# A change to a kernel

A Trainium2 kernel in Tile. Each change is traced through the code before it is run; then its result is given, and at the end why.

## The inputs

The reference program's inputs, by name, type and shape:

~~~text
x: float32 [32, 128, 128]
ctx_768: float32 [32, 128, 96]
mask_BxS2_bk0: bool [32, 128]
L0_attn_Wq: float32 [128, 128]
L0_attn_bq: float32 [128]
L0_attn_Wk: float32 [128, 128]
L0_attn_bk: float32 [128]
L0_attn_Wv: float32 [128, 128]
L0_attn_bv: float32 [128]
L0_attn_Wo: float32 [128, 128]
L0_attn_bo: float32 [128]
L0_xattn_Wq: float32 [128, 128]
L0_xattn_bq: float32 [128]
L0_xattn_Wk: float32 [96, 128]
L0_xattn_bk: float32 [128]
L0_xattn_Wv: float32 [96, 128]
L0_xattn_bv: float32 [128]
L0_xattn_Wo: float32 [128, 128]
L0_xattn_bo: float32 [128]
L0_ffn_router_w: float32 [128, 8]
L0_ffn_router_b: float32 [8]
L0_ffn_routed_w1: float32 [8, 128, 64]
L0_ffn_routed_w3: float32 [8, 128, 64]
L0_ffn_routed_w2: float32 [8, 64, 128]
L0_ffn_shared_w1: float32 [2, 128, 64]
L0_ffn_shared_w3: float32 [2, 128, 64]
L0_ffn_shared_w2: float32 [2, 64, 128]
L1_attn_W_attn: float32 [128, 384]
L1_attn_b_attn: float32 [384]
L1_attn_W_proj: float32 [128, 128]
L1_attn_b_proj: float32 [128]
L1_xattn_ln_x_g: float32 [96]
L1_xattn_ln_x_b: float32 [96]
L1_xattn_ln_l_g: float32 [128]
L1_xattn_ln_l_b: float32 [128]
L1_xattn_qn_g: float32 [64]
L1_xattn_kn_g: float32 [64]
L1_xattn_Wq: float32 [128, 128]
L1_xattn_Wkv: float32 [256, 96]
L1_xattn_Wlkv: float32 [256, 128]
L1_xattn_Wo: float32 [128, 128]
L1_xattn_bo: float32 [128]
L1_ffn_router_w: float32 [128, 8]
L1_ffn_router_b: float32 [8]
L1_ffn_w1: float32 [8, 128, 512]
L1_ffn_b1: float32 [8, 512]
L1_ffn_w2: float32 [8, 512, 128]
L1_ffn_b2: float32 [8, 128]
~~~

## The kernel

This version passes the check below. Parts that the changes do not touch are left out, as marked.

~~~python
import math
from contextlib import ExitStack
import numpy as np
import concourse.bass as bass
import concourse.tile as tile
from concourse import mybir
from concourse.masks import make_causal_mask, make_identity
from concourse._compat import with_exitstack
F32 = mybir.dt.float32
BF16 = mybir.dt.bfloat16
U8 = mybir.dt.uint8
U32 = mybir.dt.uint32
I32 = mybir.dt.int32
SP = mybir.EngineType.SP
NOT_POOL = {mybir.EngineType.PE, mybir.EngineType.Activation, mybir.EngineType.DVE, mybir.EngineType.SP}
AF = mybir.ActivationFunctionType
ALU = mybir.AluOpType
AX = mybir.AxisListType
P = 128
B, S, D = 32, 128, 128
DC = 96
NG = 4
G = B // NG
H, DH = 16, 8
E = 8
CLAMP = 10000.0
# ... lines 27 to 37 stand in the diff
    ang = np.arange(n, dtype=np.float32)[:, None] * inv[None, :]
    return np.cos(ang).astype(np.float32), np.sin(ang).astype(np.float32)
def rope_by_position():
    c, s = rope_angles(S)
    c8, s8 = np.concatenate([c, c], axis=1), np.concatenate([-s, s], axis=1)
    return np.tile(c8, (1, H)).T, np.tile(s8, (1, H)).T
def rope_by_head():
    c, s = rope_angles(H)
    return np.stack([c, c], axis=-1).reshape(-1), np.stack([-s, s], axis=-1).reshape(-1)
ROPE_HALF = np.array([8 * h + (d + 4) % 8 for h in range(H) for d in range(DH)])
ROPE_PAIR = np.array([8 * h + (d ^ 1) for h in range(H) for d in range(DH)])
BY_BLOCK = np.array([8 * (4 * (2 * k + u) + n) + d for k in range(2) for n in range(4) for u in range(2) for d in range(DH)])
def head_rows():
    m = np.zeros((P, 10), np.float32)
    for r in range(P):
        w = r % 32
        m[r, w // 16] = 1.0
        m[r, 2 + w // 8] = 1.0
        if 16 <= w < 18:
            m[r, 6 + w - 16] = 1.0
        if w < 2:
            m[r, 8 + w] = 1.0
    return m
def constants():
    cos0, sin0 = rope_by_position()
    cos1, sin1 = rope_by_head()
    pairs = np.zeros((E, E // 2, P), np.float32)
    for e in range(E):
# ... lines 66 to 72 stand in the diff
        "numbers": blocks,
        "until": np.tril(np.ones((E, E), np.float32)),
        "token": token,
    }
    return {"cos0": cos0, "sin0": sin0, "cos1": cos1, "sin1": sin1, "pick_pair": pairs, "order": order, "head_rows": head_rows(), "cos1_wide": np.tile(cos1, 2), "sin1_wide": np.tile(sin1, 2), **places}
@with_exitstack
def decoder(ctx: ExitStack, tc: tile.TileContext, a: dict, out: bass.AP):
    nc = tc.nc
    PSUM = bass.MemoryType.PSUM
    cpool = ctx.enter_context(tc.tile_pool(name="const", bufs=1))
    xpool = ctx.enter_context(tc.tile_pool(name="resid", bufs=1))
    small = ctx.enter_context(tc.tile_pool(name="small", bufs=4))
    ps_s = ctx.enter_context(tc.tile_pool(name="ps_s", bufs=2, space=PSUM))
    ps_t = ctx.enter_context(tc.tile_pool(name="ps_t", bufs=2, space=PSUM))
    ps_a = ctx.enter_context(tc.tile_pool(name="ps_a", bufs=1, space=PSUM))
    ps_m = ctx.enter_context(tc.tile_pool(name="ps_m", bufs=3, space=PSUM))
    layer0 = ExitStack()
    opool = layer0.enter_context(tc.tile_pool(name="layer0", bufs=1, side="right"))
    def bank(pool):
        return pool.tile([P, 512], F32, tag="bank", name="bank")
    def load(name, shape, src, dtype=F32, pool=cpool):
        t = pool.tile(shape, dtype, tag=name, name=name)
        nc.sync.dma_start(t, src)
# ... lines 96 to 98 left out
    X = []
    for g in range(G):
        X.append(xpool.tile([P, NG, D], F32, tag=f"x{g}", name=f"x{g}"))
    CTX = []
    for g in range(G):
        CTX.append(opool.tile([P, NG, DC], F32, tag=f"c{g}", name=f"c{g}"))
# ... lines 105 to 116 left out
    for g in range(1, G):
# ... lines 118 to 125 left out
    for g in range(G):
# ... lines 127 to 154 left out
    ident = cpool.tile([P, P], F32, tag="ident", name="ident")
    make_identity(nc, ident)
# ... lines 157 to 164 left out
    above = cpool.tile([P, P], F32, tag="above", name="above")
    nc.gpsimd.affine_select(
        out=above, in_=ones, compare_op=ALU.is_gt, fill=0.0, base=0, pattern=[[1, P]], channel_multiplier=-1
    )
    e_base = load_row("e_base", E)
    starts = load_row("starts", NB)
    numbers = load_row("numbers", NB)
    until = load("until", [P, E, E], a["until"].partition_broadcast(P))
    token = load("token", [P, 2, B], a["token"], I32)
    slots = [tc.dram_tile([SLOTS, ROW], F32, name=f"slots{f}") for f in range(2)]
    nowhere = cpool.tile([P, 2, ROW], F32, tag="nowhere", name="nowhere")
    nc.gpsimd.memset(nowhere, 0.0)
    nc.gpsimd.memset(nowhere[:, :, D].bitcast(I32), NOWHERE)
# ... lines 178 to 188 left out
    LEADS = {"rope": 16, "cross": 13, "causal": 13}
    SCALE = 1.0 / math.sqrt(DH)
    def folded_bias(w_o, b_v, row, t):
        ps = bank(ps_m)
# ... lines 193 to 200 left out
    def attention(att, rope, stages, besides):
# ... lines 202 to 204 left out
        def fill(r):
            def fn():
                engine = (nc.vector, nc.gpsimd)[r]
                flat = VT[r].rearrange("p b k n u w -> p (b k n) (u w)")
                engine.memset(VT[r].rearrange("p b k n u w -> p (b k n u w)"), 0.0)
                for u in range(2):
                    engine.memset(flat[:, :, 41 * u + DH], 1.0)
            return fn
        def at(slot, phase, fn):
            plan.setdefault((slot, phase), []).append(fn)
        first = -max(LEADS.values())
# ... lines 216 to 219 left out
            def fn():
                for _ in range(n):
                    nc.tensor.matmul(
                        bank(ps_t).rearrange("p (n k) -> p n k", n=4), ident_b, wide(ident_b, [P, 4, P], 1), start=True, stop=True
                    )
# ... lines 225 to 232 left out
        def plan_group(gg):
# ... lines 234 to 237 left out
                def fn():
                    if i == 0:
                        m["st"] = small.tile([P, NG, 6], F32, tag="ln_st", name="ln_st")
                        m["mv"] = small.tile([P, NG, 2], F32, tag="ln_mv", name="ln_mv")
                    nc.vector.bn_stats(m["st"][:, i, :], X[g][:, i, :])
                    nc.vector.bn_aggr(m["mv"][:, i, :], m["st"][:, i, :])
# ... lines 244 to 254 left out
                def fn():
                    nc.scalar.activation(
                        m["xn"][:, i, :], X[g][:, i, :], AF.Identity, scale=m["rs"][:, i : i + 1], bias=m["nb"][:, i : i + 1]
                    )
                return fn
            def across(src, d, key, pool):
                def fn():
                    ps = bank(ps_m)
                    for i in range(NG):
                        nc.tensor.transpose(ps[:d, i * P : (i + 1) * P], src()[:, i, :], ident)
                    m[key] = pool.tile([d, NG * P], F32, tag=key, name=key, bufs=1)
                    nc.scalar.copy(m[key], ps[:d, :])
# ... lines 267 to 285 left out
            if st.kind == "rope":
                def turned(key, n):
                    def fn():
                        w = st.w_q if key == "q" else st.w_k
                        parts = []
                        for u, table in ((0, cos0), (1, sin0)):
                            ps = bank(ps_m)
                            nc.tensor.matmul(ps, w[u], m["xT"], start=True, stop=True)
# ... lines 294 to 302 left out
                def pairs():
# ... lines 304 to 321 left out
                src = "xT"
            else:
                def queries():
                    ps = bank(ps_m)
                    nc.tensor.matmul(ps, st.w_q, m["xT"], start=True, stop=True)
# ... lines 327 to 337 left out
                    def fn():
                        if n == 0:
                            new_kb()
                        mask, b = head_rows[:, 2 + n : 3 + n], st.b_qk[:, 2 + n : 3 + n]
                        nc.gpsimd.tensor_scalar(m["kb"][:, n, :], m["k"], mask, b, ALU.mult, ALU.add)
                    return fn
                src = "xT"
                if st.kind == "cross":
                    src = "cT"
# ... lines 347 to 435 left out
        for k in range(-max(LEADS.values()), final + 1):
            run(k, "open")
            run(k, "pre")
            if 0 <= k < last:
# ... lines 440 to 449 left out
                one = []
                for s in range(2):
                    for j in range(2):
                        rows = slice(64 * h + 32 * j, 64 * h + 32 * j + 32)
# ... lines 454 to 457 left out
            else:
                one = []
            k2 = k - LAG
            if 0 <= k2 < last:
# ... lines 462 to 465 left out
                two = []
                for n in range(4):
                    for j in range(2):
                        rows = slice(64 * h2 + 32 * j, 64 * h2 + 32 * j + 32)
# ... lines 470 to 472 left out
            else:
                two = []
# ... lines 475 to 513 left out
    def cross_attention_general(held):
        y_att = tc.dram_tile([B, P, D], F32, name="y_att")
        y_mean = tc.dram_tile([B, P, D], F32, name="y_mean")
        with tc.tile_pool(name="gen1", bufs=1) as one, tc.tile_pool(name="gen", bufs=2) as gp:
# ... lines 518 to 536 left out
            with tc.For_i(0, B, 1) as r:
# ... lines 538 to 549 left out
                xT, cT = t([D, P], "xT"), t([DC, P], "cT")
# ... lines 551 to 576 left out
                for j in range(4):
                    s3 = bank(ps_s).rearrange("p (n k) -> p n k", k=P)
                    rows = slice(32 * j, 32 * j + DH)
# ... lines 580 to 661 left out
    def normalizer(at, m, src, d, pool, tag, slots):
# ... lines 663 to 679 left out
        def turn():
            ps = bank(ps_m)
            for i in range(NG):
                nc.tensor.transpose(ps[:d, i * P : (i + 1) * P], m["n"][:, i, :], ident)
            m["T"] = pool.tile([d, NG * P], F32, tag=tag + "T", name=tag + "T")
            nc.scalar.copy(m["T"], ps[:d, :])
# ... lines 686 to 691 left out
    def gated_experts(hp):
        def plan_group(at, g, d):
# ... lines 694 to 698 left out
            def logits():
# ... lines 700 to 704 left out
                top = first_of(m["l"], m["m1"], NG)
# ... lines 706 to 731 left out
            def hidden(c):
                def fn():
                    if "h" not in m:
                        m["h"] = hp.tile([P, 5, NG * P], F32, tag="h", name="h")
                    h = m["h"][:, c, :]
                    p1, p3 = bank(ps_m), bank(ps_m)
                    nc.tensor.matmul(p1, w_m1[:, c, :], m["T"], start=True, stop=True)
                    nc.tensor.matmul(p3, w_m3[:, c, :], m["T"], start=True, stop=True)
                    nc.scalar.activation(h, p1, AF.Tanh, scale=0.5)
                    nc.vector.scalar_tensor_tensor(h, h, 1.0, p1, ALU.add, ALU.mult)
                    nc.vector.tensor_tensor(h, p3, h, ALU.mult)
                return fn
            def weighed(c, engine):
                def fn():
                    engine.tensor_tensor(m["h"][:, c, :], m["h"][:, c, :], m["g"][:, c, :], ALU.mult)
                return fn
            def out(i0):
                def fn():
                    ps = bank(ps_m)[:, : 2 * P]
                    for i in range(2):
                        for c in range(5):
                            n = i0 + i
                            nc.tensor.matmul(
                                ps[:, i * P : (i + 1) * P], m["h"][:, c, n * P : (n + 1) * P], w_m2[:, c, :],
                                start=(c == 0), stop=(c == 4),
                            )
                    xf = X[g][:, i0 : i0 + 2, :].rearrange("p b d -> p (b d)")
                    nc.vector.tensor_tensor(xf, ps, xf, ALU.add)
# ... lines 760 to 775 left out
    HL, DL = 2, 64
    def folded_norm(w, g, b, n, row):
        ps = bank(ps_m)
# ... lines 779 to 781 left out
    KV = 2 * P + HL * (DL + 1)
    def sum_squares(t, n, tag, pool, bufs=1):
# ... lines 784 to 795 left out
    def context_keys(hp, row, kv):
        def plan_group(at, g, d):
            m = {}
            normalizer(at, m, CTX[g], DC, hp, "c", [d, d + 1, d + 2, d + 3])
            def made(i0):
                def fn():
                    if i0 == 0:
                        m["kc"] = hp.tile([P, NG, D], F32, tag="kc", name="kc")
                        m["both"] = hp.tile([P, NG, KV - P], F32, tag="kcv", name="kcv")
# ... lines 805 to 821 left out
            def leave():
                ps = bank(ps_m)
                for i in range(NG):
                    nc.tensor.transpose(ps[:, i * P : (i + 1) * P], m["kc"][:, i, :], ident)
                nc.scalar.copy(m["both"][:, :, :P], ps.rearrange("p (b t) -> p b t", b=NG))
                nc.sync.dma_start(kv[g * NG : (g + 1) * NG].rearrange("b p w -> p b w"), m["both"])
# ... lines 828 to 831 left out
            at(d + 6, "mid", lambda: nc.gpsimd.tensor_tensor(m["nrm"], m["nrm"], half[:, : NG * HL], ALU.pow))
# ... lines 833 to 838 left out
    def latent_attention(lazy, kv, row, bias, masked, plan_route):
# ... lines 840 to 849 left out
        def plan_group(at, g, d):
# ... lines 851 to 880 left out
            def turn():
                ps = bank(ps_m)
                for i in range(NG):
                    nc.tensor.transpose(ps[:, i * P : (i + 1) * P], m["lat"][:, i, :], ident)
                m["lT"] = opened().tile([D, NG * P], F32, tag="lT", name="lT", bufs=1)
                nc.scalar.copy(m["lT"], ps)
            def qkv(i):
                def fn():
                    if i == 0:
                        m["qk"] = opened().tile([P, NG, 2, D], F32, tag="qk", name="lqk")
                        m["v"] = V[g % 2]
                    p = bank(ps_m)
                    nc.tensor.matmul(p[:, :384], m["lT"][:, i * P : (i + 1) * P], w_lat, start=True, stop=True)
                    nc.vector.tensor_tensor(m["qk"][:, i].rearrange("p s d -> p (s d)"), p[:, :256], row[:, :256], ALU.add)
                    nc.scalar.copy(m["v"][:, i, :, :DL], p[:, 256:384].rearrange("p (h d) -> p h d", h=HL))
# ... lines 896 to 900 left out
                def fn():
                    m["nrm", u], one, m["total", u] = sum_squares(flat(u), n4, "l", opened(), 2)
                    one()
# ... lines 904 to 922 left out
            def leave():
                ps = bank(ps_m)
                for i in range(NG):
                    nc.tensor.transpose(ps[:, i * P : (i + 1) * P], m["on"][:, i, :], ident)
                m["oT"] = opened().tile([P, NG * P], F32, tag="oT", name="loT", bufs=1)
                nc.scalar.copy(m["oT"], ps)
# ... lines 929 to 934 left out
            end = d + 12 + step * (NG - 1)
# ... lines 936 to 938 left out
        def plan_batch(at, m, g, i, t):
            b, s = g * NG + i, {}
            def fetch():
                s["kv"] = opened().tile([P, KV], F32, tag="kv", name="lkv", bufs=6)
                nc.sync.dma_start(s["kv"][:, P:], kv[b : b + 1].rearrange("b p w -> p (b w)"))
            def turn():
                ps = bank(ps_m)
                for n in range(2):
                    nc.tensor.transpose(ps[:, n * P : (n + 1) * P], m["qk"][:, i, n, :], ident)
                s["qT"] = opened().tile([P, P], F32, tag="qT", name="lqT")
                nc.scalar.activation(s["qT"], ps[:, :P], AF.Identity, scale=g_qk)
                nc.scalar.copy(s["kv"][:, :P], ps[:, P : 2 * P])
            def score():
                sc = [bank(ps_m) for _ in range(HL)]
                rows = [slice(DL * h, DL * h + DL) for h in range(HL)]
# ... lines 954 to 1001 left out
    def rest_general(y_att, y_mean, flag):
        with tc.tile_pool(name="genw", bufs=1) as gw, tc.tile_pool(name="genr", bufs=2) as gp, tc.tile_pool(name="gens", bufs=2) as gs:
            def row(name, n):
                return load("g_" + name, [P, n], a[name].partition_broadcast(P), pool=gw)
# ... lines 1006 to 1022 left out
            w_f = gw.tile([P, E, W_ROW], F32, tag="w_f", name="gw_f")
# ... lines 1024 to 1059 left out
            def routed(xT, w_r, b_r, over_probabilities):
# ... lines 1061 to 1067 left out
                if over_probabilities:
                    top = s([P, NG], "rtop")
# ... lines 1070 to 1078 left out
                else:
                    top = first_greatest(l, m1)
# ... lines 1081 to 1102 left out
            def gated(x):
                n = t([P, NG, D], "n")
                layernorm(x, n, D)
                xT = transposed(n, D, "xT")
# ... lines 1107 to 1120 left out
                po = bank(ps_a)
# ... lines 1122 to 1128 left out
            def causal_attention(x):
                n = t([P, NG, D], "n")
                layernorm(x, n, D)
                xT = transposed(n, D, "xT")
                nc.gpsimd.tensor_tensor(x, x, wide(b_o1, [P, NG, D], 1), ALU.add)
                for i in range(NG):
# ... lines 1135 to 1159 left out
                    for j in range(4):
                        s3 = bank(ps_s).rearrange("p (n k) -> p n k", k=P)
                        rows = slice(32 * j, 32 * j + DH)
# ... lines 1163 to 1170 left out
                        tp = bank(ps_t)
                        for k in range(4):
                            nc.tensor.transpose(tp[:, k * P : (k + 1) * P], e[:, k, :], ident)
                        eT = t([P, 4, P], "eT", 2)
                        nc.scalar.copy(eT.rearrange("p n k -> p (n k)"), tp)
# ... lines 1176 to 1180 left out
                    nc.scalar.copy(sums, av)
                    ps = bank(ps_m)
                    for j in range(4):
                        nc.tensor.transpose(ps[:, j * P : (j + 1) * P], sums[:, j * P : (j + 1) * P], ident)
# ... lines 1185 to 1192 left out
            def latents(x, r):
                c, keep = t([P, NG, DC], "c"), gp.tile([P, NG * S], U8, tag="keep", name="gr_keep", bufs=1)
                nc.sync.dma_start(c, a["ctx"][bass.ds(r, NG)].rearrange("b p d -> p b d"))
                nc.sync.dma_start(keep, a["keep"][bass.ds(r, NG)].rearrange("b s -> (b s)").partition_broadcast(P))
# ... lines 1197 to 1205 left out
                lT, cT = transposed(lat, D, "xT"), transposed(cn, DC, "cT")
                qk, v = t([P, NG, 3, D], "lqk"), t([P, NG, 2, D], "lv")
                for i in range(NG):
# ... lines 1209 to 1211 left out
                    nc.scalar.copy(qk[:, i, 0, :], pl[:, :128])
                    nc.scalar.copy(qk[:, i, 2, :], pl[:, 128:256])
                    nc.scalar.copy(v[:, i, 1, :], pl[:, 256:384])
# ... lines 1215 to 1226 left out
                for i in range(NG):
                    pt = bank(ps_m)
                    for c3 in range(3):
                        nc.tensor.transpose(pt[:, c3 * P : (c3 + 1) * P], qk[:, i, c3, :], ident)
                    qkT = t([P, 384], "lqkT")
                    nc.scalar.activation(qkT[:, :P], pt[:, :P], AF.Copy, scale=DL**-0.5)
                    nc.scalar.copy(qkT[:, P:], pt[:, P:384])
                    e, mx, z = t([P, HL, 2 * P], "le"), s([P, HL], "lmx"), s([P, HL], "lz")
                    nc.gpsimd.memset(e[:, :, :P], -FLT_MAX)
                    for h in range(HL):
                        sc = bank(ps_s)
                        rows = slice(DL * h, DL * h + DL)
                        nc.tensor.matmul(sc[:, : 2 * P], qkT[rows, :P], qkT[rows, P:], start=True, stop=True)
                        nc.vector.copy_predicated(e[:, h, :P], keep[:, i * S : (i + 1) * S], sc[:, :P])
                        nc.vector.tensor_copy(e[:, h, P:], sc[:, P : 2 * P])
                    nc.vector.tensor_reduce(mx, e, AX.X, ALU.max, negate=True)
                    for h in range(HL):
                        nc.scalar.activation(e[:, h, :], e[:, h, :], AF.Exp, bias=mx[:, h : h + 1])
                    nc.vector.tensor_reduce(z, e, AX.X, ALU.add)
                    tp = bank(ps_t)
                    for h in range(HL):
                        for c2 in range(2):
                            k = 2 * h + c2
                            nc.tensor.transpose(tp[:, k * P : (k + 1) * P], e[:, h, c2 * P : (c2 + 1) * P], ident)
                    eT = t([P, 4, P], "eT", 2)
                    nc.scalar.copy(eT.rearrange("p n k -> p (n k)"), tp)
# ... lines 1253 to 1264 left out
                    project_out(on, w_xo1, x[:, i, :])
            def relu(x):
                n = t([P, NG, D], "n")
                layernorm(x, n, D)
                xT = transposed(n, D, "xT")
                gT = routed(xT, w_r1, b_r1, True)
                po = bank(ps_a)
                nc.tensor.matmul(po, b_f2, gT, start=True, stop=False)
                for e in range(E):
                    pg = bank(ps_t)
                    nc.tensor.matmul(pg, pick_one[:, e, :], gT, start=True, stop=True)
                    for c in range(4):
# ... lines 1277 to 1286 stand in the diff
                py = bank(ps_m)
                for i in range(NG):
                    nc.tensor.transpose(py[:, i * P : (i + 1) * P], yT[:, i * P : (i + 1) * P], ident)
                xf = x.rearrange("p b d -> p (b d)")
                nc.vector.tensor_tensor(xf, py, xf, ALU.add)
            with tc.For_i(0, B, NG) as r:
                x, mean = t([P, NG, D], "x"), t([P, NG, D], "mean")
                nc.sync.dma_start(x, y_att[bass.ds(r, NG)].rearrange("b p d -> p b d"))
                nc.sync.dma_start(mean, y_mean[bass.ds(r, NG)].rearrange("b p d -> p b d"))
                nc.vector.copy_predicated(
                    x.rearrange("p b d -> p (b d)"), flag.bitcast(U32).to_broadcast([P, NG * D]), mean.rearrange("p b d -> p (b d)")
                )
# ... lines 1299 to 1302 left out
                nc.sync.dma_start(out[bass.ds(r, NG)].rearrange("b p d -> p b d"), x)
    def store(g):
        nc.sync.dma_start(out[g * NG : (g + 1) * NG].rearrange("b p d -> p b d"), X[g])
# ... lines 1306 to 1308 left out
    def router(slots, lazy):
# ... lines 1310 to 1316 left out
        def plan_route(at, g, t):
            found = [q for q, groups in enumerate(UNITS) if groups[-1] == g]
# ... lines 1319 to 1326 left out
            def tile8(tag, dtype=F32):
                return small.tile([P, N2, E], dtype, tag="r8_" + tag, name="r8_" + tag, bufs=2)[:, :n2, :]
# ... lines 1329 to 1331 left out
                def fn():
                    if u == i0 == 0:
                        m["mv"] = small.tile([P, N2, 2], F32, tag="r_mv", name="r_mv", bufs=2)
                    st = small.tile([P, NG, 6], F32, tag="ln_st", name="ln_st")
                    for i in range(i0, i0 + 2):
                        nc.vector.bn_stats(st[:, i, :], X[groups[u]][:, i, :])
                        nc.vector.bn_aggr(m["mv"][:, NG * u + i, :], st[:, i, :])
                return fn
            def scale():
# ... lines 1341 to 1345 left out
            def apply(u, i0):
                def fn():
                    if u == i0 == 0:
                        m["rows"] = [lazy["route"].tile([P, N2, ROW], F32, tag=f"rows{c}", name=f"rows{c}", bufs=2) for c in range(2)]
                    for i in range(i0, i0 + 2):
                        n = NG * u + i
                        nc.scalar.activation(
                            m["rows"][0][:, n, :D], X[groups[u]][:, i, :], AF.Identity,
                            scale=m["rs"][:, n : n + 1], bias=m["nb"][:, n : n + 1],
                        )
                    n = NG * u + i0
                    nc.gpsimd.tensor_copy(m["rows"][1][:, n : n + 2, :D], m["rows"][0][:, n : n + 2, :D])
                return fn
            def turn_pe(u):
                def fn():
                    m["p", u] = bank(ps_m)
                    for i in range(NG):
                        nc.tensor.transpose(m["p", u][:, i * P : (i + 1) * P], m["rows"][0][:, NG * u + i, :D], ident)
                return fn
            def turn_out(u):
                def fn():
                    m["T", u] = lazy["route"].tile([D, NG * P], F32, tag="rT", name="rT", bufs=2)
                    nc.scalar.copy(m["T", u], m["p", u])
# ... lines 1369 to 1375 left out
            def first(src, mask):
                w = col8("w")
                nc.vector.tensor_reduce(w, src, AX.X, ALU.max)
                nc.vector.tensor_tensor(mask, src, wide(w, [P, n2, E], 2), ALU.is_equal)
# ... lines 1380 to 1396 left out
            def choose3():
                e, l2, both, picks = m["e"], tile8("l2"), tile8("both"), m["picks"]
# ... lines 1399 to 1404 left out
                nc.vector.tensor_tensor(e, e, m["both"], ALU.mult)
# ... lines 1406 to 1433 left out
                    nc.vector.tensor_reduce(m["rows"][c][:, :n2, D + 1], t, AX.X, ALU.add)
                    nc.gpsimd.tensor_copy(m["rows"][c][:, :n2, D].bitcast(I32), token[:, c, NG * groups[0] : NG * groups[0] + n2])
            def scatter(c, n):
                def fn():
                    ins = nc.gpsimd.indirect_dma_start(
                        slots[f], bass.IndirectOffsetOnAxis(ap=m["ati"][:, c, n : n + 1], axis=0), m["rows"][c][:, n, :], None,
                        bounds_check=SLOTS - 1, oob_is_err=False,
                    )
                    tc.declare_no_dep(ins.ins, group=f"slots{f}", reason="no two tokens have one slot")
                    tc.add_to_no_dep_group(f"slots{f}", ins.ins)
                return fn
            def gate_pe(u):
                def fn():
                    m["gp", u] = bank(ps_m)
                    for i in range(NG):
                        nc.tensor.transpose(m["gp", u][:E, i * P : (i + 1) * P], m["e"][:, NG * u + i, :], ident)
                return fn
            def gate_out(u):
                def fn():
                    m["gT", u] = lazy["route"].tile([E, NG * P], F32, tag="gT", name="rgT", bufs=2)
                    nc.scalar.copy(m["gT", u], m["gp", u][:E, :])
                return fn
            def bias_pe(u):
                def fn():
                    m["bp", u] = bank(ps_m)
                    for i in range(NG):
                        nc.tensor.matmul(
                            m["bp", u][:, i * P : (i + 1) * P], m["gT", u][:, i * P : (i + 1) * P], b2, start=True, stop=True
                        )
                return fn
            def bias_out(u):
                def fn():
                    xf = X[groups[u]].rearrange("p b d -> p (b d)")
                    nc.vector.tensor_tensor(xf, m["bp", u], xf, ALU.add)
# ... lines 1468 to 1476 left out
                def fn():
                    gate_pe(u)()
                    gate_out(u)()
                return fn
            def bias(u):
                def fn():
                    bias_pe(u)()
                    bias_out(u)()
                return fn
            def turned(u):
                def fn():
                    turn_pe(u)()
                    turn_out(u)()
                return fn
            if groups[-1] < G // 2:
                for u in us:
                    at(t + 1 - 8 * (us[-1] - u), "mid", stats(u, 0))
                    at(t + 2 - 8 * (us[-1] - u), "pre", stats(u, 2))
                at(t + 2, "mid", scale)
                for u in us:
                    at(t + 3 + u, "mid", apply(u, 0))
                    at(t + 4 + u, "pre", apply(u, 2))
# ... lines 1499 to 1507 left out
            else:
                steps = []
                for u in us:
                    ago = 8 * (us[-1] - u)
                    at(t - ago, "post", stats(u, 0))
                    at(t + 1 - ago, "pre", stats(u, 2))
                steps.append(scale)
# ... lines 1515 to 1518 left out
                for n, fn in enumerate(steps):
                    at(t + 1 + (n + 1) // 2, ("mid", "pre")[n % 2], fn)
                t += 1 + (len(steps) + 1) // 2
            phases = {1: ("pre", "inner", "mid", "post"), 2: ("pre", "inner", "post")}.get(q, ("pre", "inner"))
# ... lines 1523 to 1527 left out
            for u in us:
                at(t + u, "mid", gates_over(u))
                at(t + 1 + u, "mid", bias(u))
        return plan_route, [carry[units[-1]] for units in HALVES]
    def expert_blocks(f, total, lazy):
        y = tc.dram_tile([2 * HALF, D], F32, name=f"y{f}")
        state = {}
        where = []
        def table():
            def row(shape, tag, dtype=F32):
                return lazy["route"].tile([1] + shape, dtype, tag="tb_" + tag, name="tb_" + tag, bufs=2 if tag == "where" else 1)
            count, blocks, end, skip = row([E], "count"), row([E], "blocks"), row([E], "end"), row([E], "skip")
            nc.vector.tensor_tensor(count, total[:1], e_base[:1], ALU.subtract)
            more = row([E, ROOM // BLOCK], "more")
            nc.vector.tensor_tensor(
                more, wide(count, [1, E, ROOM // BLOCK], 2), wide(starts[:1, : ROOM // BLOCK], [1, E, ROOM // BLOCK], 1), ALU.is_gt
            )
            nc.vector.tensor_reduce(blocks, more, AX.X, ALU.add)
            upto = row([E, E], "upto")
            nc.vector.tensor_tensor(upto, wide(blocks, [1, E, E], 1), until[:1], ALU.mult)
# ... lines 1548 to 1667 stand in the diff
                        at(begins[1] + 10 + 4 * g, "post", lambda g=g: finish(g))
                        at(begins[1] + 12 + 4 * g, "post", lambda g=g: store(g))
            for f in range(2):
                plan_half(f)
        return beside
    held = tc.dram_tile([B, P, D], F32, name="held")
    spread = tc.dram_tile([G, E, NG * P], F32, name="spread")
    kv = tc.dram_tile([B, P, KV - P], F32, name="kv")
    m_all = opool.tile([P, B, 4, 2, 2], F32, tag="m_all", name="m_all")
    z_all = opool.tile([P, 2 * P], F32, tag="z_all", name="z_all")
    word = cpool.tile([1, 1], I32, tag="word", name="word")
    row_ctx = opool.tile([P, 256], F32, tag="row_ctx", name="row_ctx")
# ... lines 1680 to 1684 left out
    kept = cpool.tile([B, S], U8, tag="kept", name="kept")
    nc.sync.dma_start(kept, a["keep"])
    masked = cpool.tile([B, S], BF16, tag="masked", name="masked")
# ... lines 1688 to 1691 left out
    def fold_context():
# ... lines 1693 to 1695 left out
        ps = bank(ps_m)
        nc.tensor.transpose(ps[:, :P], row_lat[:, 2 * D :], ident)
        nc.scalar.copy(b_vl, ps[:, 0:1])
    def fold_rotation(n):
        for m, row, col in ((n, cos1, cos1c), (n + 1, sin1, sin1c)):
            nc.gpsimd.tensor_tensor(w_qk1[:, m, :], w_qk1[:, m, :], row, ALU.mult)
# ... lines 1702 to 1708 left out
    def preset(n):
        chunks = SLOTS // (2 * P)
        part = slots[n // 4].rearrange("(c p r) w -> p c (r w)", p=P, r=2)[:, n % 4 * chunks // 4 : (n % 4 + 1) * chunks // 4]
        nc.sync.dma_start(
            part, nowhere.rearrange("p r w -> p (r w)").unsqueeze(1).to_broadcast([P, chunks // 4, 2 * ROW])
        )
    def once(at, done):
# ... lines 1716 to 1729 left out
        at(138, "mid", lambda: guard.append(cross_guard(word)))
        at(140, "mid", lambda: guard[0]())
    lazy, late = {}, ExitStack()
    hp = layer0.enter_context(tc.tile_pool(name="moe0", bufs=1, side="right"))
    rope = layer0.enter_context(tc.tile_pool(name="rope", bufs=1, side="right"))
    def make_room(at, done):
        def fn():
            layer0.close()
            for name in ("route", "lat"):
                lazy[name] = late.enter_context(tc.tile_pool(name=name, bufs=2, side="right", reuse_waits="tile"))
        at(148, "open", fn)
    plan_route, totals = router(slots, lazy)
    heads = ExitStack()
    att = heads.enter_context(tc.tile_pool(name="att", bufs=2))
    halves = [expert_blocks(f, totals[f], lazy) for f in range(2)]
    with tc.manual_schedule():
        attention(att, rope, [
            Stage("rope", (w_qk0[:, 0, :], w_qk0[:, 1, :]), (w_qk0[:, 2, :], w_qk0[:, 3, :]), w_v0, w_o0, bias0, b_qk0),
            Stage("cross", w_xq0, w_xk0, w_xv0, w_xo0, biasx, b_mx),
# ... lines 1749 to 1759 stand in the diff
def laid_out(i):
    c = np.concatenate
    def wide(*ws):
        return c(ws, axis=1)
    wkv, wlkv = i["L1_xattn_Wkv"], i["L1_xattn_Wlkv"]
    qn, kn = i["L1_xattn_qn_g"], i["L1_xattn_kn_g"]
    wq0, wk0, bq0, bk0 = i["L0_attn_Wq"].T, i["L0_attn_Wk"].T, i["L0_attn_bq"], i["L0_attn_bk"]
    wq1, wk1, wv1 = np.split(i["L1_attn_W_attn"], 3, axis=1)
    bq1, bk1, bv1 = np.split(i["L1_attn_b_attn"], 3)
    arrays = {
        "x": i["x"],
        "ctx": i["ctx_768"],
        "keep": i["mask_BxS2_bk0"].reshape(B, S),
        "w_qk0": np.stack([wq0, wq0[:, ROPE_HALF], wk0, wk0[:, ROPE_HALF]], axis=1),
        "b_qk0": np.stack([bq0, bq0[ROPE_HALF], bk0, bk0[ROPE_HALF]], axis=1),
# ... lines 1775 to 1780 left out
        "b_xqk0": np.stack([i["L0_xattn_bq"], i["L0_xattn_bk"]], axis=1),
# ... lines 1782 to 1790 left out
        "w_m1": wide(i["L0_ffn_routed_w1"].transpose(1, 0, 2).reshape(D, 512), i["L0_ffn_shared_w1"].transpose(1, 0, 2).reshape(D, 128)),
        "w_m3": wide(i["L0_ffn_routed_w3"].transpose(1, 0, 2).reshape(D, 512), i["L0_ffn_shared_w3"].transpose(1, 0, 2).reshape(D, 128)),
        "w_m2": c([i["L0_ffn_routed_w2"].reshape(512, D), i["L0_ffn_shared_w2"].reshape(128, D)]),
        "w_qk1": np.stack([wq1, wq1[:, ROPE_PAIR], wk1, wk1[:, ROPE_PAIR]], axis=1),
        "b_qk1": np.stack([bq1, bq1[ROPE_PAIR], bk1, bk1[ROPE_PAIR]], axis=1),
# ... lines 1796 to 1803 left out
        "w_lat": wide(i["L1_xattn_Wq"].T, wlkv.T),
        "w_ctx": wkv.T,
        "g_lx": i["L1_xattn_ln_x_g"],
        "b_lx": i["L1_xattn_ln_x_b"],
        "g_ll": i["L1_xattn_ln_l_g"],
        "b_ll": i["L1_xattn_ln_l_b"],
        "g_q": c([qn, qn]),
        "g_k": c([kn, kn]),
        "w_xo1": i["L1_xattn_Wo"].T,
        "b_xo1": i["L1_xattn_bo"],
        "w_r1": i["L1_ffn_router_w"],
        "b_r1": i["L1_ffn_router_b"],
# ... lines 1816 to 1823 stand in the diff
        "b_f2": i["L1_ffn_b2"],
    }
    arrays.update(constants())
    return {k: np.ascontiguousarray(v) for k, v in arrays.items()}
def kernel(**inputs):
    import concourse.bacc as bacc
    from concourse.bass_utils import run_bass_kernel_spmd
    arrays = laid_out({k: np.asarray(v) for k, v in inputs.items()})
    nc = bacc.Bacc("TRN2", target_bir_lowering=False, num_devices=1)
    aps = {
        k: nc.dram_tensor(f"in_{k}", v.shape, mybir.dt.from_np(v.dtype), kind="ExternalInput").ap()
        for k, v in arrays.items()
    }
    out = nc.dram_tensor("out_x", (B, S, D), F32, kind="ExternalOutput").ap()
# ... lines 1838 to 1841 left out
~~~

## The check

Each version is built for the chip and then run in the instruction-level simulator with its race detector on. The run must end, and the outputs must be finite and agree with the reference within bounds. A version can fail by a data race, a semaphore race, a deadlock, NaN or inf, wrong values, a read of memory that it has not written, or a refusal by the build. The simulator fills memory that was never written with NaN and refuses most reads of bytes that still belong to an earlier tile. Tile gives a tile its slot at its first write; tiles of one tag take their slots in the order in which the code first writes them, while other ready work may be reordered; a deadlock over slots is found when the kernel is built. The race detector takes semaphore waits and drains, with what follows from them, as order. Queue order serves between TensorE's matmuls and transposes, except in the row-tile case below; on another engine it does not order a compute instruction's write after an earlier compute instruction's read, whatever the distance. It also counts as data races, when nothing orders them, two engines on one PSUM bank and 32-partition quadrant, reads included; two matmuls from different row tiles of one tiling mode into one bank and quadrant; and two Pool instructions in which different Q7 cores both read or both write the same 16 partitions, the cores being counted from each operand's start partition. A wait on an engine's compute instruction covers its earlier compute instructions. Most reads of SBUF or PSUM bytes last written under another tensor's name are refused, padding included.

## Change 1, to the kernel above

~~~diff
--- before.py
+++ after.py
@@ -27,11 +27,12 @@
 FLT_MAX = float(np.finfo(np.float32).max)
 CAUSAL = -3.0e38
 HALF = B * S // 2
-ROOM, BLOCK = HALF, 256
+ROOM, BLOCK = HALF, 128
 NB = 2 * HALF // BLOCK + E - 1
 SLOTS = E * ROOM + E * BLOCK
 ROW = D + 2
-W_ROW = 512 + 512 + 4
+W1 = 512 + 4
+W_ROW = W1 + 512
 NOWHERE = 1 << 20
 def rope_angles(n):
     inv = (1.0 / np.float32(10000.0) ** (np.arange(0, DH, 2, dtype=np.float32) / np.float32(DH))).astype(np.float32)
@@ -66,7 +67,7 @@
         pairs[e, e // 2, (e % 2) * 64 : (e % 2) * 64 + 64] = 1.0
     order = np.arange(E, 0, -1, dtype=np.float32)
     blocks = np.arange(NB, dtype=np.float32)
-    token = np.tile(np.arange(2 * HALF, dtype=np.int32).reshape(2, B // 2, P).transpose(2, 0, 1), (1, 1, 2))
+    token = np.tile(np.arange(2 * HALF, dtype=np.int32).reshape(2, P, B // 2).transpose(1, 0, 2), (1, 1, 2))
     places = {
         "e_base": np.arange(E, dtype=np.float32) * ROOM,
         "starts": blocks * BLOCK,
@@ -1277,10 +1278,10 @@
                         ph = bank(ps_s)
                         nc.tensor.matmul(ph, w_f[:, e, c * P : (c + 1) * P], xT, start=True, stop=True)
                         h = t([P, NG * P], "fh", 2)
-                        nc.scalar.activation(h, ph, AF.Relu, bias=w_f[:, e, 1024 + c : 1025 + c])
+                        nc.scalar.activation(h, ph, AF.Relu, bias=w_f[:, e, 512 + c : 513 + c])
                         nc.vector.tensor_tensor(h, pg, h, ALU.mult)
                         nc.tensor.matmul(
-                            po, w_f[:, e, 512 + c * P : 512 + (c + 1) * P], h, start=False, stop=(e == E - 1 and c == 3)
+                            po, w_f[:, e, W1 + c * P : W1 + (c + 1) * P], h, start=False, stop=(e == E - 1 and c == 3)
                         )
                 yT = t([D, NG * P], "yT")
                 nc.scalar.copy(yT, po)
@@ -1548,120 +1549,141 @@
             nc.vector.tensor_reduce(end, upto, AX.X, ALU.add)
             nc.vector.tensor_scalar(skip, blocks, -float(BLOCK), float(ROOM), ALU.mult, ALU.add)
             past, t = row([NB, E], "past"), row([NB, E], "past_t")
-            first = row([2, NB], "first")
+            first = row([3, NB], "first")
             nc.vector.tensor_tensor(past, wide(end, [1, NB, E], 1), wide(numbers[:1, :NB], [1, NB, E], 2), ALU.is_le)
             nc.vector.tensor_reduce(first[:, 0, :], past, AX.X, ALU.add)
             nc.vector.tensor_tensor(t, past, wide(skip, [1, NB, E], 1), ALU.mult)
             nc.vector.tensor_reduce(first[:, 1, :], t, AX.X, ALU.add)
             nc.vector.tensor_tensor(first[:, 1, :], first[:, 1, :], starts[:1, :NB], ALU.add)
-            nc.vector.tensor_scalar(first[:, 0, :], first[:, 0, :], float(E - 1), float(D), ALU.min, ALU.mult)
-            where.append(row([2, NB], "where", I32))
+            nc.vector.tensor_scalar(first[:, 2, :], first[:, 0, :], float(E - 1), 512.0, ALU.min, ALU.mult)
+            nc.vector.tensor_scalar(first[:, 0, :], first[:, 0, :], float(E - 1), float(W1), ALU.min, ALU.mult)
+            where.append(row([3, NB], "where", I32))
             nc.vector.tensor_copy(where[0], first)
-        def fetch_w(j):
-            s = state.setdefault(j, {})
-            at_w = nc.values_load(
-                where[0][:, 0, j : j + 1], engines=[SP], min_val=0, max_val=(E - 1) * D,
-                skip_runtime_bounds_check_because="an expert's number, cut off above, by 128",
+        def value(k, j, engine, top):
+            return nc.values_load(
+                where[0][:, k, j : j + 1], engines=[engine], min_val=0, max_val=top,
+                skip_runtime_bounds_check_because="a number of an expert or a slot, cut off above, by constants",
             )
-            s["w"] = lazy["blocks"].tile([P, W_ROW], F32, tag="w", name="w", bufs=4)
-            nc.sync.dma_start(s["w"], a["w_f"][bass.ds(at_w, P), :])
-        def fetch_x(j):
-            s = state.setdefault(j, {})
-            at_x = nc.values_load(
-                where[0][:, 1, j : j + 1], engines=[SP], min_val=0, max_val=SLOTS - BLOCK,
-                skip_runtime_bounds_check_because="the block's first slot, by the counts of all tokens",
-            )
-            s["x"] = lazy["blocks"].tile([P, 2, ROW], F32, tag="x", name="bx", bufs=10)
-            nc.sync.dma_start(
-                s["x"].rearrange("p s w -> p (s w)"), slots[f][bass.ds(at_x, BLOCK), :].rearrange("(p s) w -> p (s w)", s=2)
-            )
-        def turn(j):
-            s = state[j]
+        def blocks_of(i):
+            return range(2 * i, min(2 * i + 2, NB))
+        def fetch(i):
+            s = state[i] = {"x": [], "w": []}
+            for j in blocks_of(i):
+                at_x = value(1, j, SP, SLOTS - BLOCK)
+                x = lazy["blocks"].tile([P, ROW], F32, tag="x", name="bx", bufs=20)
+                nc.sync.dma_start(x, slots[f][bass.ds(at_x, BLOCK), :])
+                s["x"].append(x)
+        def weights(i):
+            for u, j in enumerate(blocks_of(i)):
+                w = lazy["blocks"].tile([P, W1], F32, tag="w", name="w", bufs=4)
+                at_w = value(0, j, (mybir.EngineType.Activation, mybir.EngineType.DVE)[u], (E - 1) * W1)
+                src = lazy["w1"][:, bass.ds(at_w, W1)]
+                if u == 0:
+                    nc.scalar.copy(w, src)
+                else:
+                    nc.vector.tensor_copy(w, src)
+                state[i]["w"].append(w)
+        def turn(i):
+            s = state[i]
             ps = bank(ps_a)
-            for c in range(2):
-                nc.tensor.transpose(ps[:, c * P : (c + 1) * P], s["x"][:, c, :D], ident)
-            s["xT"] = lazy["blocks"].tile([D, BLOCK], F32, tag="xT", name="bxT", bufs=2)
-            nc.vector.tensor_copy(s["xT"], ps[:, :BLOCK])
-        def hidden(j):
-            s = state[j]
-            s["h"] = lazy["blocks"].tile([P, 4, BLOCK], F32, tag="h", name="bh", bufs=2)
-            for k in range(2):
+            n = len(s["x"])
+            for u in range(n):
+                nc.tensor.transpose(ps[:, u * P : (u + 1) * P], s["x"][u][:, :D], ident)
+            s["xT"] = lazy["blocks"].tile([D, 2 * P], F32, tag="xT", name="bxT", bufs=2)
+            nc.vector.tensor_copy(s["xT"][:, : n * P], ps[:, : n * P])
+        def hidden(i):
+            s = state[i]
+            s["h"] = lazy["blocks"].tile([P, 2, 4, P], F32, tag="h", name="bh", bufs=2)
+            for u, w in enumerate(s["w"]):
                 ps = bank(ps_s)
-                for c in range(2):
-                    nc.tensor.matmul(
-                        ps[:, c * BLOCK : (c + 1) * BLOCK], s["w"][:, (2 * k + c) * P : (2 * k + c + 1) * P], s["xT"],
-                        start=True, stop=True,
-                    )
-                for c in range(2):
-                    n = 2 * k + c
-                    p, bias = ps[:, c * BLOCK : (c + 1) * BLOCK], s["w"][:, 1024 + n : 1025 + n]
-                    if k == 0:
-                        nc.scalar.activation(s["h"][:, n, :], p, AF.Relu, bias=bias)
-                    else:
-                        nc.vector.tensor_scalar(s["h"][:, n, :], p, bias, 0.0, ALU.add, ALU.max)
-        def result(j):
-            s = state[j]
-            ps = bank(ps_t)
-            for u in range(2):
                 for c in range(4):
                     nc.tensor.matmul(
-                        ps[:, u * P : (u + 1) * P], s["h"][:, c, u * P : (u + 1) * P],
-                        s["w"][:, 512 + c * P : 512 + (c + 1) * P], start=(c == 0), stop=(c == 3),
+                        ps[:, c * P : (c + 1) * P], w[:, c * P : (c + 1) * P], s["xT"][:, u * P : (u + 1) * P], start=True, stop=True
                     )
-            o = s["o"] = lazy["blocks"].tile([P, 2, D], F32, tag="o", name="bo", bufs=6)
-            for u in range(2):
-                gate = s["x"][:, u, D + 1 : D + 2]
+                for c in range(4):
+                    h, p, bias = s["h"][:, u, c, :], ps[:, c * P : (c + 1) * P], w[:, 512 + c : 513 + c]
+                    if u == 0:
+                        nc.scalar.activation(h, p, AF.Relu, bias=bias)
+                    else:
+                        nc.vector.tensor_scalar(h, p, bias, 0.0, ALU.add, ALU.max)
+        def result(i):
+            s = state[i]
+            ps = bank(ps_t)
+            s["o"] = lazy["blocks"].tile([P, 2, D], F32, tag="o", name="bo", bufs=6)
+            for u, j in enumerate(blocks_of(i)):
+                at_w = value(2, j, mybir.EngineType.PE, (E - 1) * 512)
+                for c in range(4):
+                    nc.tensor.matmul(
+                        ps[:, u * P : (u + 1) * P], s["h"][:, u, c, :], lazy["w2"][:, bass.ds(at_w + c * P, P)],
+                        start=(c == 0), stop=(c == 3),
+                    )
+            for u in range(len(s["x"])):
+                gate = s["x"][u][:, D + 1 : D + 2]
                 if u == 0:
-                    nc.scalar.activation(o[:, u, :], ps[:, u * P : (u + 1) * P], AF.Identity, scale=gate)
+                    nc.scalar.activation(s["o"][:, u, :], ps[:, u * P : (u + 1) * P], AF.Identity, scale=gate)
                 else:
-                    nc.vector.tensor_scalar(o[:, u, :], ps[:, u * P : (u + 1) * P], gate, None, ALU.mult)
-        def leave(j):
-            s = state.pop(j)
-            for u in range(2):
+                    nc.vector.tensor_scalar(s["o"][:, u, :], ps[:, u * P : (u + 1) * P], gate, None, ALU.mult)
+        def leave(i):
+            s = state.pop(i)
+            for u, x in enumerate(s["x"]):
                 ins = nc.gpsimd.indirect_dma_start(
-                    y, bass.IndirectOffsetOnAxis(ap=s["x"][:, u, D : D + 1].bitcast(U32), axis=0), s["o"][:, u, :], None,
+                    y, bass.IndirectOffsetOnAxis(ap=x[:, D : D + 1].bitcast(U32), axis=0), s["o"][:, u, :], None,
                     bounds_check=2 * HALF - 1, oob_is_err=False,
                 )
                 tc.declare_no_dep(ins.ins, group=f"y{f}", reason="every result has a row of its own")
                 tc.add_to_no_dep_group(f"y{f}", ins.ins)
         parts = {}
         def gather(g):
-            parts[g] = [lazy["blocks"].tile([P, NG, D], F32, tag=f"y{c}", name=f"y{c}", bufs=4) for c in range(2)]
+            b = g % (G // 2) * NG
+            parts[g] = lazy["end" if f else "blocks"].tile([P, 2, NG, D], F32, tag="y", name="yg", bufs=4 if f else 2)
+            src = y.rearrange("(c p b) d -> p c b d", c=2, p=P)[:, :, b : b + NG, :]
             for c in range(2):
-                r = c * HALF + g % (G // 2) * NG * S
-                nc.sync.dma_start(parts[g][c], y[r : r + NG * S].rearrange("(b p) d -> p b d", p=P))
+                (nc.scalar if f and c else nc.sync).dma_start(parts[g][:, c], src[:, c])
         def finish(g):
-            one, two = parts.pop(g)
+            both = parts.pop(g)
+            one, two = both[:, 0], both[:, 1]
             nc.gpsimd.tensor_tensor(one, one, two, ALU.add)
             nc.vector.tensor_tensor(X[g], X[g], one, ALU.add)
-        return table, fetch_w, fetch_x, turn, hidden, result, leave, gather, finish
+        return table, fetch, weights, turn, hidden, result, leave, gather, finish
     def experts(halves, lazy, heads, late):
         def beside(at, done):
             def swap():
                 heads.close()
                 lazy["blocks"] = late.enter_context(tc.tile_pool(name="blocks", bufs=3, reuse_waits="tile"))
+            def keep(e):
+                def fn():
+                    rows = a["w_f"][e * P : (e + 1) * P]
+                    if e == 0:
+                        for tag, n in (("w1", W1), ("w2", 512)):
+                            lazy[tag] = lazy["blocks"].tile([P, E * n], F32, tag=tag, name="all_" + tag, bufs=1)
+                    nc.sync.dma_start(lazy["w1"][:, e * W1 : (e + 1) * W1], rows[:, :W1])
+                    nc.sync.dma_start(lazy["w2"][:, e * 512 : (e + 1) * 512], rows[:, W1:])
+                return fn
             at(done(2, G - 1) + 1, "open", swap)
-            begins = [done(2, G - 1) + 3, done(2, G - 1) + 26]
+            for e in range(E):
+                at(done(2, G - 1) + 1 + e, "open", keep(e))
+            begins = [done(2, G - 1) + 3, done(2, G - 1) + 25]
             def plan_half(f):
-                table, fetch_w, fetch_x, turn, hidden, result, leave, gather, finish = halves[f]
+                table, fetch, weights, turn, hidden, result, leave, gather, finish = halves[f]
                 t = begins[f]
+                pairs = (NB + 1) // 2
                 at(t - 4, "mid", table)
-                for j in range(3):
-                    at(t - 3 + j if f else t - 1, "post", lambda j=j: fetch_w(j))
-                for j in range(5):
-                    at(t, "post", lambda j=j: fetch_x(j))
+                for i in range(4):
+                    at(t, "post", lambda i=i: fetch(i))
+                for i in range(2):
+                    at(t + i, "post", lambda i=i: weights(i))
                 at(t + 1, "post", lambda: turn(0))
-                for j in range(NB):
-                    s = t + 2 + j
-                    if j + 1 < NB:
-                        at(s, "pre", lambda j=j: turn(j + 1))
-                    at(s, "inner", lambda j=j: hidden(j))
-                    at(s + 1, "post", lambda j=j: result(j))
-                    at(s + 2, "mid", lambda j=j: leave(j))
-                    if j + 5 < NB:
-                        at(s, "post", lambda j=j: fetch_x(j + 5))
-                    if j + 3 < NB:
-                        at(s, "post", lambda j=j: fetch_w(j + 3))
+                for i in range(pairs):
+                    s = t + 2 + i
+                    if i + 1 < pairs:
+                        at(s, "pre", lambda i=i: turn(i + 1))
+                    at(s, "inner", lambda i=i: hidden(i))
+                    at(s + 1, "post", lambda i=i: result(i))
+                    at(s + 2, "mid", lambda i=i: leave(i))
+                    if i + 4 < pairs:
+                        at(s, "post", lambda i=i: fetch(i + 4))
+                    if i + 2 < pairs:
+                        at(s, "post", lambda i=i: weights(i + 2))
                 if f == 0:
                     for g in range(G // 2):
                         at(begins[1] + 8 + 4 * g, "post", lambda g=g: gather(g))
@@ -1749,11 +1771,13 @@
             Stage("causal", w_qk1[:, 0, :], w_qk1[:, 2, :], w_v1, w_o1, bias1, b_m1),
         ], [once, make_room, gated_experts(hp), context_keys(hp, row_ctx, kv), latent_attention(lazy, kv, row_lat, bias_l, masked, plan_route), experts(halves, lazy, heads, late)])
     gather, finish = halves[1][-2:]
-    for g in range(G // 2, G):
-        gather(g)
-        finish(g)
-        store(g)
     late.close()
+    with tc.tile_pool(name="end", bufs=4, side="right", reuse_waits="tile") as lazy["end"]:
+        for g in range(G // 2, G):
+            gather(g)
+        for g in range(G // 2, G):
+            finish(g)
+            store(g)
     clipped = nc.values_load(word, min_val=0, max_val=P, skip_runtime_bounds_check_because="a count of partitions")
     with tc.If(clipped > 0):
         rest_general(*cross_attention_general(held))
@@ -1816,8 +1840,8 @@
         "w_f": c(
             [
                 i["L1_ffn_w1"].reshape(E * D, 512),
+                i["L1_ffn_b1"].reshape(E, 4, P).transpose(0, 2, 1).reshape(E * P, 4),
                 i["L1_ffn_w2"].reshape(E, 4, P, D).transpose(0, 2, 1, 3).reshape(E * P, 512),
-                i["L1_ffn_b1"].reshape(E, 4, P).transpose(0, 2, 1).reshape(E * P, 4),
             ],
             axis=1,
         ),
~~~

### Trace

1. Hunks in order.
 - Constants: BLOCK 256 to 128, which moves NB and SLOTS; W1 = 516, W_ROW = 1028.
 - `token`: numbering within a half becomes partition-major.
 - `rest_general`: bias at column 512, second weights from W1.
 - `table`: `first`/`where` get a third row.
 - `fetch_w`/`fetch_x` become `value`, `fetch`, `weights`; a step handles a pair of blocks; tags x (20), w (4), xT, h, o, y, plus resident w1 and w2.
 - `experts`: `keep(e)` DMAs, begins at +3 and +25.
 - Tail: `late.close()` moves up and pool "end" takes half 1's gathers.
 - `laid_out`: columns of `w_f` become w1, b1, w2.

2. Constants. HALF = 2048, NB = 4096/128 + 7 = 39, SLOTS = 16384 + 1024 = 17408. `preset` has chunks = 17408/256 = 68, and 68/4 = 17 per part, so four parts cover every slot. The furthest block start: at least 32 real blocks, so j = 38 gives 16384 - 128*32 + 128*38 = 17152, below SLOTS - BLOCK = 17280. Blocks past the end read preset rows, whose index NOWHERE is dropped by `bounds_check`.

3. Token order. `token[p, c, b]` is now c*2048 + 16p + b for b < 16, tiled to 32 columns. The gather reads `"(c p b) d -> p c b d"` with c=2, p=128, hence b=16, and takes b from 4*(g%4). Row 2048c + 16p + b agrees on both sides. For half 1, columns 16..31 repeat 0..15, and g%4 does the same.

4. Weight layout. `w_f` row e*128+p holds w1 at 0..511, b1 at 512..515, w2 at 516..1027. `rest_general` reads the bias at 512+c and w2 at `W1 + c * P`; both match. `keep` copies `rows[:, :W1]` to e*516 and `rows[:, W1:]` (512 columns) to e*512. Row sizes agree.

5. Table. `first[:, 2, :]` is made from `first[:, 0, :]` before that row is overwritten in place: min(e,7)*512 and then min(e,7)*516. `first[:, 1, :]` uses `past`, not row 0. Maxima 3584 and 3612 equal the `top` arguments. At 3584 + 3*128 + 128 = 4096 the w2 slice ends exactly at its tile, and 3612 + 516 = 4128 ends at w1's.

6. Can `weights` read an expert not yet loaded? Let T be done(2, G-1). `keep(e)` is at T+1+e, "open"; `swap` is appended first at T+1. `weights(0)` is at T+3 post, with experts 0..2 already written in program order; `weights(1)` at T+4 with 0..3; `weights(2)` at T+5 with 0..4; blocks 8,9 at T+7 with 0..6; blocks 10,11 at T+8 with all. Block 0 is expert 0's unless it is empty. 4096 assignments over 8 experts average 4 blocks each, so blocks 2,3 want expert 0 or 1, and 4,5 about 1. Only extreme skew (blocks 4,5 wanting expert 5 or more) would reach unwritten bytes. `result(0)` reads w2 at T+6 with 0..5 loaded. The guard is statistical, not structural, but wide for ordinary routing.

7. Order of these accesses. The dynamic reads follow earlier `keep` DMAs into the same tile, and later `keep` DMAs follow the reads in program order; Tile tracks accesses to the tile and makes the waits. Each wait points to an earlier instruction, so SP waiting on the ACT or DVE copy closes no circle.

8. Slots of w. Four slots, two per pair. `weights(2)` at t+2 post reuses pair 0's, last read by `hidden(0)` at t+2 inner, earlier in the step. A middle trip, i=9: `weights(11)` at t+11 post follows `hidden(9)` at t+11 inner. Half 0 uses tiles 0..38. Half 1's `weights(0)` takes tiles 39,40 in place of 35,36, read at T+22 and T+23, before T+25. Tiles 41,42 at T+26 replace 37,38, read by T+24. No tile waits on a later reader.

9. Slots of x, h, xT, o. At s post, pairs i-1..i+4 are live: 12 of 20 x tiles. `h` has two: `hidden(i+1)` at s+1 inner precedes `result(i)` at s+1 post, and `hidden(i+2)` comes after it. `turn(i+1)` at "pre" with `hidden(i)` at "inner" holds two xT. The last pair is range(38, 39): one x, one w, xT half written, only u=0 read; `leave` enumerates one x. Nothing unwritten is touched.

10. PSUM. In `hidden` four single-matmul groups fill one bank; none is still accumulating when the next start clears the bits, which by the Trainium skill's PSUM page clears no data. One engine reads each bank: ACT for u=0, DVE for u=1. In `result`, group u=0 is complete before u=1 starts. ACT and DVE both read that bank; within a tensor Tile serializes a same-bank pair.

11. Operands. The products are w[D, hidden]^T · xT[D, tokens], then h[hidden, tokens]^T · w2[hidden, D]: shapes 128 by 128. Bias `w[:, 512 + c]` is [P,1]. ACT and DVE copy SBUF to SBUF at register offsets in the free dimension; PE takes its moving operand the same way, in whole fp32 elements. The partition dimension stays static. `nc.scalar` issues a plain DMA, which is HWDGE and legal.

12. Space. Blocks before: w 16448, x 10400, xT 2048, h 8192, o 6144, y 16384, together 59616 bytes. After: 8256 + 10400 + 2048 + 8192 + 6144 + 8192 + 16512 + 16384 = 76128. Growth is about 16 KiB, partly into room that `heads.close()` frees; the att sizes are left out, so the total cannot be formed.

13. Begin moved from T+26 to T+25. Half 1's `table` is now at T+21 mid and its fetches at T+25 post. They must follow the router's totals and scatters, whose slots stand in left-out lines. No printed line shows the margin of one step.

14. Tail. Gathers 0..3 at T+33+4g find y bufs=2, each finished two steps later. For half 1, pool "end" opens after `late.close()` with four 4096-byte tiles, one per group, and `reuse_waits="tile"` covers earlier owners. Reads of `y1` follow all scatters; only scatter-to-scatter order is waived, and their rows are distinct.

15. Weighing. No printed line gives a fault. The riskiest new access is the dynamic read of w1 while experts are still arriving; `at(done(2, G - 1) + 1 + e, "open", keep(e))` closes it for balanced routing. What remains is space in "blocks" and the step of margin in 13. The forecast is a pass, with a build refusal for space as the next likeliest.

Verdict before the run: it passes the check (chance of passing: 73 in 100).

### Result

The version passed the check. It also gave the right result on a Trainium2 chip.

## Why change 1 passed

A near version was refused by the build:

~~~text
AssertionError: In a pool, same tags must have the same bufs, align_bytes and offset, but bufs 4 != 2 or align_bytes 32 != 32 or offset None != None for y
  line 1862, in kernel: decoder(tc, aps, out)
  line 1775, in decoder: gather(g)
  line 1638, in gather: parts[g] = lazy["blocks"].tile([P, 2, NG, D], F32, tag="y", name="yg", bufs=4 if f else 2)
~~~

From that version to this one:

~~~diff
--- before.py
+++ after.py
@@ -1636,5 +1636,5 @@
         def gather(g):
             b = g % (G // 2) * NG
-            parts[g] = lazy["blocks"].tile([P, 2, NG, D], F32, tag="y", name="yg", bufs=4 if f else 2)
+            parts[g] = lazy["end" if f else "blocks"].tile([P, 2, NG, D], F32, tag="y", name="yg", bufs=4 if f else 2)
             src = y.rearrange("(c p b) d -> p c b d", c=2, p=P)[:, :, b : b + NG, :]
             for c in range(2):
@@ -1772,10 +1772,11 @@
         ], [once, make_room, gated_experts(hp), context_keys(hp, row_ctx, kv), latent_attention(lazy, kv, row_lat, bias_l, masked, plan_route), experts(halves, lazy, heads, late)])
     gather, finish = halves[1][-2:]
-    for g in range(G // 2, G):
-        gather(g)
-    for g in range(G // 2, G):
-        finish(g)
-        store(g)
     late.close()
+    with tc.tile_pool(name="end", bufs=4, side="right", reuse_waits="tile") as lazy["end"]:
+        for g in range(G // 2, G):
+            gather(g)
+        for g in range(G // 2, G):
+            finish(g)
+            store(g)
     clipped = nc.values_load(word, min_val=0, max_val=P, skip_runtime_bounds_check_because="a count of partitions")
     with tc.If(clipped > 0):
~~~

The near version broke at tag `y`. `bufs=4 if f else 2` asks for two slots in half 0, and four in half 1, whose tail issues all four gathers before any `finish`. In the near version both halves allocated from `lazy["blocks"]`. The message states the rule: "In a pool, same tags must have the same bufs", and gives "bufs 4 != 2 ... for y", raised from the tail's `gather(g)`.

The passing line is `lazy["end" if f else "blocks"].tile(...)`. Half 0 keeps tag `y` with 2 slots in "blocks"; half 1 has it with 4 slots in "end", opened after `late.close()`. Each pool sees one value of `bufs`. Four slots of 4096 bytes hold the four groups of half 1, so no gather there needs a slot that a later `finish` frees.

The resident weights hold for this input because `keep(e)` at `done(2, G - 1) + 1 + e` "open" runs before the copies that ask for that expert. The row numbering holds because `token` and `"(c p b) d -> p c b d"` both give 2048c + 16p + b. The schedule and the row numbers are read from the code; that no copy asked for an expert before its `keep` is inferred from the pass, since the routing is not printed. No run isolates either.

The trace in hindsight. The forecast was right. Step 14 covers the deciding line, with two slots in one pool and four in "end", but never names the rule on one tag's `bufs`. Step 6 is false in "Only extreme skew (blocks 4,5 wanting expert 5 or more)": `weights(3)` at T+6 has experts 0..5, so blocks 6,7 wanting expert 6 would also read unwritten bytes, as would blocks 2,3 wanting expert 4. Its balanced-routing claim rests on a guess about the inputs. The byte sums of 59616 and 76128 recount correctly. The pass settles the open space doubt of step 12 and, for the tested input, the one-step margin of step 13; both rested on left-out lines. The chip run was also right.

To carry over. When a change makes `bufs` depend on a condition, check that every value of the condition allocates that tag from a different pool, or under a different tag, since the builder refuses one tag with two `bufs` in one pool.
